# A change to a kernel

A Trainium2 kernel in raw Bass. Each change is traced through the code before it is run; then its result is given, and at the end why.

## The inputs

The reference program's inputs, by name, type and shape:

~~~text
x: float32 [4096, 256]
src: int32 [65536]
dst: int32 [65536]
edge_attr_16: float32 [65536, 16]
edge_weight: float32 [65536]
L0_gnn_vn_emb0: float32 [256]
L0_gnn_We: float32 [5, 16, 256]
L0_gnn_be: float32 [5, 256]
L0_gnn_W1: float32 [5, 256, 512]
L0_gnn_b1: float32 [5, 512]
L0_gnn_W2: float32 [5, 512, 256]
L0_gnn_b2: float32 [5, 256]
L0_gnn_bn_g: float32 [5, 256]
L0_gnn_bn_b: float32 [5, 256]
L0_gnn_bn_m: float32 [5, 256]
L0_gnn_bn_v: float32 [5, 256]
L0_gnn_Wv1: float32 [4, 256, 256]
L0_gnn_bv1: float32 [4, 256]
L0_gnn_vn_g: float32 [4, 256]
L0_gnn_vn_b: float32 [4, 256]
L0_gnn_vn_m: float32 [4, 256]
L0_gnn_vn_v: float32 [4, 256]
L0_gnn_Wv2: float32 [4, 256, 256]
L0_gnn_bv2: float32 [4, 256]
L1_gnn_W_rel: float32 [256, 256]
L1_gnn_b_rel: float32 [256]
L1_gnn_W_root: float32 [256, 256]
L1_gnn_gamma: float32 [256]
L1_gnn_beta: float32 [256]
L2_gnn_W: float32 [256, 256]
L2_gnn_att_src: float32 [8, 32]
L2_gnn_att_dst: float32 [8, 32]
L2_gnn_bias: float32 [256]
L3_gnn_W1: float32 [256, 256]
L3_gnn_b1: float32 [256]
L3_gnn_W2: float32 [256, 256]
L3_gnn_b2: float32 [256]
L3_gnn_W3: float32 [256, 256]
L3_gnn_b3: float32 [256]
~~~

## The kernel

This version passes the check below. Parts that the changes do not touch are left out, as marked.

~~~python
import numpy as np
import concourse.bass as bass
from concourse import mybir
from contextlib import ExitStack
F32 = mybir.dt.float32
I32 = mybir.dt.int32
ALU = mybir.AluOpType
ACT = mybir.ActivationFunctionType
AX = mybir.AxisListType
P = 128
N = 4096
D = 256
E = 65536
FE = 16
L = 5
DH = 2 * D
HEADS = 8
C = D // HEADS
NB = N // P
NT = E // P
U = 8
NO = NT // U
OB = 4
NG = NO // OB
RING = OB * U
# ... lines 26 to 28 left out
GW = D + HEADS
AW = D + HEADS + 1
# ... lines 31 to 34 left out
PLAIN, MESSAGE, WEIGHTED = range(3)
def build(nc, x, src, dst, edge_attr, edge_weight, vn_emb0, We, be, W1, b1, W2, b2, bn_g, bn_b, bn_m, bn_v,
# ... lines 37 to 39 left out
    with ctx:
# ... lines 41 to 44 left out
        def sem(name):
            return ctx.enter_context(nc.semaphore(name))
# ... lines 47 to 51 left out
        H = sb("H", [P, NB * D])
        AGG = sb("AGG", [P, NB * AW])
        Y = sb("Y", [P, NB * D])
# ... lines 55 to 58 left out
        S = sb("S", [P, U, P])
# ... lines 60 to 64 left out
        ident = sb("ident", [P, P])
        ident_b = sb("ident_b", [P, P], BF16)
        ones = sb("ones", [P, P])
# ... lines 68 to 71 left out
        w1_sb = sb("w1_sb", [P, 2, DH])
        w2_sb = sb("w2_sb", [P, 4, D])
        wa_sb = sb("wa_sb", [P, 2, D])
        wb_sb = sb("wb_sb", [P, 2, D])
        b1_col = sb("b1_col", [P, 4])
        rows = sb("rows", [P, 5, D])
        bias_row = sb("bias_row", [P, D])
        scale_row = sb("scale_row", [P, D])
        be_row = sb("be_row", [P, D])
        vn = sb("vn", [P, D])
        tin = sb("tin", [P, 2, D])
        tT = sb("tT", [P, 2, 2 * P])
        tT2 = sb("tT2", [P, 2, 2 * P])
        hT = sb("hT", [P, 2, DH])
        tab = sb("tab", [P, 2, GW])
# ... lines 87 to 96 left out
        a_src = sb("a_src", [P, NB, HEADS])
        a_dst = sb("a_dst", [P, NB, HEADS])
# ... lines 99 to 116 left out
        psE = pb("psE", [P, 4 * 512])
        psAT = pb("psAT", [P, 2 * 512])
        psA = psAT[:, 0:512]
        psT = psAT[:, 512:1024]
        psO = pb("psO", [P, 512])
        psV = pb("psV", [P, 512])
# ... lines 123 to 143 left out
        t_copied = sem("t_copied")
        hid_done = sem("hid_done")
        hid_relu = sem("hid_relu")
        o_done = sem("o_done")
        o_used = sem("o_used")
        tab_ready = sem("tab_ready")
        stored = [sem("stored0"), sem("stored1")]
# ... lines 151 to 170 left out
        def flat(ap):
            return ap.rearrange("p a b -> p (a b)")
        def copied(o, i):
            return nc.vector.tensor_scalar(o, i, 1.0, None, ALU.mult)
        def row_bcast(ap):
            return ap.partition_broadcast(P)
        def span_of(eng, h):
            v = eng.value_load(span_row[0:1, bass.ds(2 * h, 1)], min_val=NB, max_val=NB * NB + NB - 1)
            lo = nc.s_assert_within(v & (NB - 1), 0, NB - 1,
                                    skip_runtime_bounds_check_because="the low bits")
            cnt = nc.s_assert_within(v >> (NB.bit_length() - 1), 1, NB,
                                     skip_runtime_bounds_check_because="1 to NB blocks")
            return eng.snap(lo), eng.snap(cnt)
        def units(eng, lo, cnt, unit):
            unit(lo, True)
            with eng.If(cnt > 1):
                with eng.Fori(1, cnt) as j:
                    unit(nc.s_assert_within(lo + j, 0, NB - 1,
                                            skip_runtime_bounds_check_because="lo + cnt <= NB") if lo is not None
# ... lines 190 to 197 left out
        def next_indices(act, k, i, ob):
            for q in range(U * ob, U * ob + U):
                act.wait_ge(gathered[q], 16 * (NG * k + i + 1))
            nc.scalar.copy(idx[:, U * ob:U * ob + U],
                           src_i[:, bass.ds(nc.s_assert_within(
                               (i + 1) & (NG - 1), 0, NG - 1,
                               skip_runtime_bounds_check_because="the low bits") * RING + U * ob, U)]
                           ).then_inc(idx_ready, 1)
        def gather_rows(pool, k, table, gw):
            with pool.Fori(0, NG) as i:
                for ob in range(OB):
                    pool.wait_ge(octet_free, NO * k + OB * i + 1 + ob)
                    pool.wait_ge(idx_ready, NO * k + OB * i + ob + 1)
                    pool.sem_inc(idx_seen, 1)
                    for q in range(U * ob, U * ob + U):
# ... lines 213 to 219 stand in the diff
                    seen = loads(sp) if loads else None
                    if kind == MESSAGE:
                        with sp.Fori(0, NG) as i:
                            for ob in range(OB):
                                o = NO * l + OB * i + ob
                                sp.wait_ge(encoded, U * (o + 1))
                                sp.dma_start(stk[:, ob, :], stack_table[bass.ds((OB * i + ob) * P, P), :]
                                             ).then_inc(stk_in[ob], 16)
                    if seen:
                        seen(sp)
                @block.gpsimd
                def _(pool):
                    gather_rows(pool, k, node_table, D)
                @block.tensor
                def _(pe):
                    if first_work:
                        first_work[0](pe)
                    def encode(i, ob):
                        o = NO * l + OB * i + ob
                        pe.wait_ge(stk_in[ob], 16 * (NG * l + i + 1))
# ... lines 240 to 247 left out
                    with pe.Fori(0, NG) as i:
                        for ob in range(OB):
# ... lines 250 to 257 left out
                            def unit(_, first):
                                c = pe.snap(npe)
                                pe.wait_ge(unit_added, c + 2 * U)
                                for u in range(U):
                                    q = U * ob + u
                                    if first:
                                        if kind in (MESSAGE, WEIGHTED):
                                            pe.wait_ge(message, NT * k + U * h + u + 1)
                                        else:
                                            pe.wait_ge(gathered[q], 16 * (NG * k + i + 1))
                                    if u % 4 == 0:
                                        pe.wait_ge(onehot_ready, c + u + 4)
                                    ins = nc.tensor.matmul(psA[:, 0:D], S[:, u, :], ring[:, q, 0:D],
                                                           start=(u == 0), stop=(u == U - 1))
                                    if u % 4 == 3:
                                        ins.then_inc(onehot_used, 4)
# ... lines 274 to 279 stand in the diff
                        first_work[1](act)
                    with act.Fori(0, NG) as i:
                        for ob in range(OB):
                            for q in range(U * ob, U * ob + U):
                                if kind == MESSAGE:
                                    act.wait_ge(pre_added, NT * l + RING * i + q + U + 1)
                                    nc.scalar.activation(ring[:, q, 0:D], ring[:, q, 0:D], ACT.Relu
                                                         ).then_inc(message, 1)
                                if kind == WEIGHTED:
                                    act.wait_ge(gathered[q], 16 * (NG * k + i + 1))
                                    nc.scalar.activation(ring[:, q, 0:D], ring[:, q, 0:D], ACT.Copy,
# ... lines 291 to 296 stand in the diff
                    nc.vector.memset(psA[:, 0:D], 0.0)
                    dve.reg_mov(last_blk, 0)
                    dve.drain()
                    if first_work:
                        first_work[2](dve)
                    if first_dve:
                        first_dve(dve)
                    def add_sums():
                        b = nc.s_assert_within(dve.snap(last_blk), 0, NB - 1,
                                               skip_runtime_bounds_check_because="a unit's block")
                        a = AGG[:, bass.ds(b * AW, D)]
                        return nc.vector.tensor_tensor(a, a, psA[:, 0:D], ALU.add)
                    with dve.Fori(0, NG) as i:
                        for ob in range(OB):
# ... lines 311 to 313 left out
                            def messages():
                                for u in range(U):
                                    q = U * ob + u
                                    dve.wait_ge(gathered[q], 16 * (NG * k + i + 1))
                                    if u == 0:
                                        dve.wait_ge(encoded, U * o + U + OB * U)
                                    nc.vector.tensor_tensor(ring[:, q, 0:D], ring[:, q, 0:D],
                                                            psE[:, D * u:D * u + D], ALU.add).then_inc(pre_added, 1)
                            def unit(blk, first):
                                c = dve.snap(nd)
                                if first and kind == MESSAGE:
                                    messages()
                                one_hots(dve, h, blk, c, 0)
                                dve.wait_ge(onehot_used, c + U)
                                dve.wait_ge(unit_added, c + U)
                                add_sums().then_inc(unit_added, U)
                                one_hots(dve, h, blk, c, 1)
# ... lines 331 to 336 stand in the diff
                    add_sums()
        def max_pass(k):
            with nc.Block() as block:
                @block.gpsimd
                def _(pool):
                    with pool.Fori(0, NG) as i:
                        for g in range(GR):
                            pool.wait_ge(scoresT, GR * i + g + 1)
                            pool.wait_ge(idx_ready, NO * k + OB * i + OB // GR * (g + 1))
                            pool.sem_inc(idx_seen, 1)
                            for q in range(MT * g, MT * g + MT):
                                nc.gpsimd.indirect_dma_start(
                                    gs[:, HEADS * q:HEADS * q + HEADS], None, score_table,
                                    bass.IndirectOffsetOnAxis(ap=idx[:, q:q + 1], axis=0)).then_inc(gathered[q], 16)
                @block.tensor
                def _(pe):
                    with pe.Fori(0, NG) as i:
                        for g in range(GR):
                            n = GR * i + g
                            for q in range(MT * g, MT * g + MT):
                                pe.wait_ge(gathered[q], 16 * (NG * k + i + 1))
                            pe.wait_ge(d16_ready, n + 1)
                            nc.tensor.transpose(psE[:, 0:P], gs[:, P * g:P * g + P], ident[:, :])
                            nc.tensor.transpose(psE[:, 512:512 + P], d16[:, :], ident[:, :]).then_inc(scoresT, 1)
                            pe.wait_ge(runs_ready, n + 1)
                            nc.tensor.transpose(psE[:, 1024:1024 + P], run[:, :], ident[:, :])
                            nc.tensor.transpose(psE[:, 1536:1536 + P], last[:, :], ident[:, :]).then_inc(runsT, 1)
# ... lines 364 to 382 left out
                def _(act):
                    with act.Fori(0, NG) as i:
                        for ob in range(OB):
                            next_indices(act, k, i, ob)
                @block.vector
                def _(dve):
# ... lines 389 to 398 left out
                    def merge_last(c, signal=True):
# ... lines 400 to 411 left out
                        a = am[:, bass.ds(nc.s_assert_within(
                            dve.snap(last_blk), 0, NB - 1,
                            skip_runtime_bounds_check_because="a unit's block") * HEADS, HEADS)]
                        nc.vector.tensor_tensor(a, a, cmax[:, :], ALU.max)
                        dve.drain()
                    with dve.Fori(0, 2 * NG if GR == 2 else NG) as n:
# ... lines 418 to 450 left out
                        nc.vector.tensor_tensor(run[:, :], run[:, :], last[:, :], ALU.mult).then_inc(runs_ready, 1)
# ... lines 452 to 470 left out
        def attend_pass(k, loads):
# ... lines 472 to 478 left out
            def sums_bank(eng, c):
                start = nc.s_assert_within((c & U) * (512 // U), 0, 512,
                                           skip_runtime_bounds_check_because="0 or 512")
# ... lines 482 to 496 left out
            with nc.Block() as block:
                @block.sync
                def _(sp):
                    loads(sp)
                @block.gpsimd
                def _(pool):
                    gather_rows(pool, k, att_table, GW)
                @block.tensor
                def _(pe):
# ... lines 506 to 546 left out
                    with pe.Fori(0, NG) as i:
                        for ob in range(OB):
                            h = OB * i + ob
                            def sums(c, first, u0, u1):
                                bank = sums_bank(pe, c)
                                for u in range(u0, u1):
                                    if first:
                                        pe.wait_ge(weighed, U * h + u + 1)
                                    elif u % 4 == 0:
                                        pe.wait_ge(b_made, pe.snap(nx_pe) + u + 4)
                                    ins = nc.tensor.matmul(bank, S_of[ob if first else OB][:, u, :],
                                                           ring[:, U * ob + u, 0:AW],
                                                           start=(u == 0), stop=(u == U - 1))
                                    if u % 4 == 3:
                                        ins.then_inc(b_used, 4)
# ... lines 562 to 578 left out
                def _(act):
                    act.reg_mov(na_act, 0)
                    def look_up(i, ob):
                        h = OB * i + ob
                        cnt = act.value_load(span_row[0:1, bass.ds(2 * h + 1, 1)], min_val=1, max_val=NB)
                        def unit(_, first):
                            c = act.snap(na_act)
                            for g in range(2):
                                act.wait_ge(a_turned, c + U + 4 * g + 4)
                                act.wait_ge(a_found, c + 4 * g + 4)
                                nc.scalar.copy(ST[:, 512 * g:512 * g + 512], turnedS[g]).then_inc(a_copied, 4)
                            act.reg_add(na_act, na_act, U)
                        units(act, None, cnt, unit)
                    def exp(i, ob):
                        act.wait_ge(logits, OB * i + ob + 1)
                        nc.scalar.activation(ring[:, U * ob:U * ob + U, D:GW], al[:, :, :], ACT.Exp).then_inc(exps, 1)
# ... lines 595 to 603 left out
                def _(dve):
# ... lines 605 to 635 left out
                    def exponents(i, ob):
                        h = OB * i + ob
                        r = slice(U * ob, U * ob + U)
                        for q in range(U * ob, U * ob + U):
                            dve.wait_ge(gathered[q], 16 * (NG * k + i + 1))
# ... lines 641 to 649 left out
                        nc.vector.tensor_tensor(al[:, :, :], al[:, :, :], found[:, :, HEADS:2 * HEADS],
                                                ALU.subtract).then_inc(logits, 1)
# ... lines 652 to 656 left out
                    with dve.Fori(0, NG) as i:
                        for ob in range(OB):
                            h = OB * i + ob
                            dve.wait_ge(exps, h + 1)
                            for u in range(U):
                                q = U * ob + u
                                hv = ring[:, q, 0:D].rearrange("p (h c) -> p h c", h=HEADS)
                                nc.vector.tensor_tensor(
                                    hv, hv, ring[:, q, D:GW].unsqueeze(2).to_broadcast([P, HEADS, C]),
                                    ALU.mult).then_inc(weighed, 1)
# ... lines 667 to 673 left out
                            def again(j, second):
                                b = in_range(hi - j)
                                for g in range(2):
                                    dve.wait_ge(b_used, dve.snap(nb_dve) + U + (0 if second else 4 * g + 4))
# ... lines 678 to 688 left out
        def staged(eng, *stages):
            ramp = max(2, (len(stages) + 1) // 2 * 2)
            for b in range(ramp):
                for s, stage in enumerate(stages):
                    if b >= s:
                        stage(b - s, (b - s) % 2, (b - s) // 2)
            with eng.Fori(ramp // 2, NB // 2) as j:
                for q in range(2):
                    for s, stage in enumerate(stages):
                        stage(2 * j + (q - s), (q - s) % 2, j + (q - s) // 2)
            for b in range(NB, NB + ramp):
                for s, stage in enumerate(stages):
# ... lines 701 to 710 stand in the diff
                return NB * m + b + 1
            def rest(b, q, hb):
                pass
            with nc.Block() as block:
                @block.sync
                def _(sp):
                    if loads:
                        loads(sp)
                    def put(b, q, hb):
                        sp.wait_ge(tab_ready, NB * st + b + 1)
                        store(sp, b, q).then_inc(stored[q], 16)
                    if store:
                        staged(sp, put)
                        for q in range(2):
                            sp.wait_ge(stored[q], 16 * ((NB // 2) * (st + 1) + 1))
                        sp.sem_inc(loads_seen, 1)
                @block.gpsimd
                def _(pool):
                    def add(b, q, hb):
                        pool.wait_ge(o_used, ready(b))
                        pool.wait_ge(stored[q], 16 * ((NB // 2) * st + hb + 1))
                        pool_post(pool, b, q).then_inc(tab_ready, 1)
                    if pool_post:
                        staged(pool, add)
                @block.vector
                def _(dve):
                    def before(b, q, hb):
                        dve.wait_ge(t_done, free(b))
# ... lines 739 to 749 stand in the diff
                        staged(dve, before, rest, after)
                @block.tensor
                def _(pe):
                    def turn(b, q, hb):
                        pe.wait_ge(t_in, ready(b))
                        pe.wait_ge(t_copied, free(b))
# ... lines 756 to 765 stand in the diff
                        pe.wait_ge(hid_relu, free(b))
                        for j in range(4):
                            for f in range(2):
                                ins = nc.tensor.matmul(psE[:, 512 * q + P * j:512 * q + P * j + P],
                                                       w1_sb[:, f, P * j:P * j + P], tT[:, q, P * f:P * f + P],
                                                       start=(f == 0), stop=(f == 1))
                        ins.then_inc(hid_done, 1)
                    def result(b, q, hb):
# ... lines 774 to 800 stand in the diff
                        for j in range(4):
                            ins = nc.scalar.activation(hT[:, q, P * j:P * j + P],
# ... lines 803 to 810 stand in the diff
            with nc.Block() as block:
                @block.vector
                def _(dve):
                    for step in steps:
                        step()
                        dve.drain()
        def on_scalar(steps):
            with nc.Block() as block:
                @block.scalar
                def _(act):
                    for step in steps:
                        step()
                        act.drain()
        def on_tensor(steps):
            with nc.Block() as block:
                @block.tensor
                def _(pe):
                    for step in steps:
                        step()
        def blk(t, b, w=D, pitch=D):
            return t[:, bass.ds(b * pitch, w)] if not isinstance(b, int) else t[:, b * pitch:b * pitch + w]
        def whole(t, w=D, pitch=D):
            return t[:, 0:NB * pitch].rearrange("p (b f) -> p b f", f=pitch)[:, :, 0:w]
        def over(row, nb=NB):
            return row.unsqueeze(1).to_broadcast([P, nb, D])
        def dma_block(*copies):
            with nc.Block() as block:
                @block.sync
                def _(sp):
                    copy_in(sp, block_copied, block_count, *copies)
        block_copied = sem("block_copied")
        block_count = [0]
        def copy_in(sp, s, count, *copies):
            for o, i in copies:
                sp.dma_start(o, i).then_inc(s, 16)
            count[0] += 16 * len(copies)
            sp.wait_ge(s, count[0])
# ... lines 848 to 854 left out
        with nc.Block() as block:
            @block.sync
            def _(sp):
                sp.dma_start(AGG[:, 0:NO * P].rearrange("p (h v) -> p h v", v=P),
                             edge_attr.rearrange("(h p u) f -> p h (u f)", p=P, u=U)).then_inc(features_in, 16)
                sp.dma_start(whole(H), x.rearrange("(b p) f -> p b f", p=P)).then_inc(x_in, 16)
        iota_t = Y[:, 0:P].bitcast(I32)
        start_t = Y[:, P:P + NB].bitcast(I32)
        with nc.Block() as block:
            @block.gpsimd
            def _(pool):
                nc.gpsimd.iota(iota_t, pattern=[[1, P]], base=0, channel_multiplier=0)
                nc.gpsimd.iota(start_t, pattern=[[P, NB]], base=0, channel_multiplier=0)
                nc.gpsimd.iota(iota_i[:, :], pattern=[[1, P]], base=0, channel_multiplier=-1)
            @block.tensor
            def _(pe):
                pe.reg_mov(npe, 0)
                pe.sem_inc(octet_free, OB)
                pe.sem_inc(onehot_used, U)
                pe.sem_inc(encoded, OB * U)
                pe.sem_inc(unit_added, U)
                pe.sem_inc(pre_added, U)
                pe.sem_inc(scoresT, GR)
                for s in (a_turned, a_copied, a_found, b_used, b_used, b_added):
                    pe.sem_inc(s, U)
                pe.sem_inc(stored[0], 16)
                pe.sem_inc(stored[1], 16)
                for s in (t_in, t_done, t_copied, hid_done, hid_relu, o_done, o_used):
                    pe.sem_inc(s, 2)
            @block.vector
            def _(dve):
                dve.reg_mov(nd, 0)
                nc.vector.memset(ones[:, :], 1.0)
                nc.vector.memset(eps[:, :], EPS)
                nc.vector.memset(ring[:, :, AW - 1:AW], 1.0)
                nc.vector.tensor_copy(dst_f[:, :], dst_i[:, :])
                nc.vector.tensor_copy(idx[:, :], src_i[:, 0:RING]).then_inc(idx_ready, OB)
# ... lines 892 to 932 left out
            def _(pool):
                nc.gpsimd.iota(iota_i[:, 0:1], pattern=[[0, 1]], base=0, channel_multiplier=1)
        slot = small2[:, 0:1]
        on_vector([
# ... lines 937 to 942 left out
            step for s_ in range(3, PARTS) for step in (
                lambda s_=s_: nc.vector.tensor_scalar(small2[:, 1:2], slot, float(s_), None, ALU.is_equal),
                lambda s_=s_: nc.vector.tensor_tensor(wpart[:, s_ % 3:s_ % 3 + 1], wpart[:, s_ % 3:s_ % 3 + 1],
# ... lines 946 to 961 left out
        with nc.Block() as block:
            @block.gpsimd
            def _(pool):
                pool.wait_ge(x_in, 16)
                nc.gpsimd.tensor_tensor(whole(H), whole(H), over(vn[:, :]), ALU.add)
                pool.drain()
                nc.gpsimd.tensor_tensor(whole(Y), whole(H), over(be_row[:, :]), ALU.add)
                pool.drain()
                pool.dma_start(node_view, whole(Y)).then_inc(first_table, 16)
                pool.wait_ge(first_table, 16)
# ... lines 972 to 996 left out
            def _(pe):
                for h in range(NO):
                    pe.wait_ge(stk_made, h + 1)
                    pe.wait_ge(stk_high, h + 1)
                    if h >= 2:
                        pe.wait_ge(stk_copied, h - 1)
                    for u in range(U):
                        ins = nc.tensor.transpose(turned_b[h % 2][:, P * u:P * u + P],
                                                  nats[h % 2][:, P * u:P * u + P], ident_b[:, :])
                    ins.then_inc(stk_turned, 1)
# ... lines 1007 to 1022 left out
            def _(sp):
                for h in range(NO):
                    sp.wait_ge(stk_copied, h + 1)
                    sp.dma_start(stack_table[P * h:P * h + P, :], stk[:, h % OB, :]).then_inc(stk_out[h % OB], 16)
                for q in range(OB):
                    sp.wait_ge(stk_out[q], 16 * (NO // OB))
# ... lines 1029 to 1038 left out
            def _(sp):
                load_we(sp, 0)
# ... lines 1041 to 1050 left out
        def layer(l, last_layer):
# ... lines 1052 to 1100 left out
            def first_dve(dve):
# ... lines 1102 to 1131 left out
                nc.vector.tensor_tensor(vtin, psV[:, 0:D], vn[:, :], ALU.add).then_inc(vn_dve, 1)
                dve.wait_ge(vn_pe, VPE * l + 2)
                nc.vector.tensor_scalar(vtT, psT[:, 0:D], 1.0, None, ALU.mult).then_inc(vn_dve, 1)
# ... lines 1135 to 1139 left out
                nc.vector.tensor_scalar(vtT, psT[:, 0:D], 1.0, None, ALU.mult).then_inc(vn_dve, 1)
# ... lines 1141 to 1144 left out
            def pre(dve, b, q):
                return nc.vector.tensor_tensor(tin[:, q, :], blk(H, b), blk(AGG, b, D, agg_pitch), ALU.add)
            def post(dve, b, q):
# ... lines 1148 to 1165 left out
            def store(sp, b, q):
                return sp.dma_start(node_rows(b), tab[:, q, 0:D])
            if last_layer:
                node_phase(l, pre, post, hidden=True, loads=lambda sp: sp.dma_start(
                    whole(Y), x.rearrange("(b p) f -> p b f", p=P)).then_inc(residual_in, 16))
            else:
                node_phase(l, pre, post, hidden=True, store=store, st=l, pool_post=table_rows,
                           loads=lambda sp: load_we(sp, l + 1))
# ... lines 1174 to 1180 left out
        tin2 = sb("tin2", [P, 2, D])
# ... lines 1182 to 1188 left out
        def layer_norm(store=None):
# ... lines 1190 to 1209 left out
                def _(act):
                    act.wait_ge(aggregated, n + 1)
                    nc.scalar.activation(rstd[:, :], mv[:, :, 1:2].rearrange("p b o -> p (b o)"),
                                         ACT.Sqrt, bias=eps[:, 0:1]).then_inc(root_ready, 1)
                    act.wait_ge(norm_ready, n + 1)
                    for b in range(1, NB, 2):
                        nc.scalar.activation(H[:, D * b:D * b + D], AGG[:, AW * b:AW * b + D], ACT.Identity,
                                             bias=shift[:, b:b + 1], scale=rstd[:, b:b + 1]
                                             ).then_inc(norm_done_act, 1)
                @block.sync
                def _(sp):
                    if store:
                        for c in range(4):
                            sp.wait_ge(norm_done, half * n + half // 4 * (c + 1))
                            sp.wait_ge(norm_done_act, half * n + half // 4 * (c + 1))
                            b = NB // 4 * c
                            sp.dma_start(store[:, b:b + NB // 4, :], whole(H)[:, b:b + NB // 4, :]
                                         ).then_inc(norm_stored, 16)
                        norms_stored[0] += 4 * 16
                        sp.wait_ge(norm_stored, norms_stored[0])
        norm_done_act = sem("norm_done_act")
        norms_stored = [0]
        def on_both(*steps, stats_too=False):
            cut = 21
            with nc.Block() as block:
                @block.vector
                def _(dve):
                    for step in steps:
                        step(nc.vector, 0, cut)
                        dve.drain()
                    if stats_too:
                        for b in range(cut):
                            block_stats(b)
                        dve.wait_ge(pool_rows, both_count[0] + 1)
                        for b in range(cut, NB):
                            block_stats(b)
                @block.gpsimd
                def _(pool):
                    for step in steps:
                        step(nc.gpsimd, cut, NB)
                        pool.drain()
                    pool.sem_inc(pool_rows, 1)
            both_count[0] += 1
        pool_rows = sem("pool_rows")
        both_count = [0]
# ... lines 1255 to 1307 stand in the diff
                   lambda: nc.vector.tensor_tensor(scale_row[:, :], scale_row[:, :], rows[:, 0, :], ALU.mult)])
        def relu(e, b0, b1):
            return e.tensor_scalar(sums(b0, b1), sums(b0, b1), 0.0, None, ALU.max)
        def add_h(e, b0, b1):
            return e.tensor_tensor(sums(b0, b1), sums(b0, b1), rows_of(H, b0, b1), ALU.add)
        def relu_add(e, b0, b1):
            if e is nc.vector:
                return e.scalar_tensor_tensor(sums(b0, b1), sums(b0, b1), 0.0, rows_of(H, b0, b1), ALU.max, ALU.add)
            relu(e, b0, b1)
            e.drain()
            return add_h(e, b0, b1)
        on_both(lambda e, b0, b1: e.tensor_tensor(sums(b0, b1), sums(b0, b1), over(scale_row[:, :], b1 - b0),
                                                  ALU.mult),
# ... lines 1321 to 1350 stand in the diff
        both = stk_f[:, 8 * P:8 * P + NB * 2 * HEADS].rearrange("p (b h) -> p b h", b=NB)
        W2 = 2 * HEADS
        on_vector([
            lambda: nc.vector.tensor_tensor(aM, aM, aD, ALU.add),
            lambda: nc.vector.scalar_tensor_tensor(aM, aM, 0.2, aM, ALU.mult, ALU.max),
            lambda: nc.vector.tensor_copy(both[:, :, 0:HEADS], a_dst[:, :, :]),
            lambda: nc.vector.tensor_copy(both[:, :, HEADS:2 * HEADS], a_max[:, :, :]),
            lambda: nc.vector.tensor_copy(tgt[:, :, 0:W2], both),
            lambda: nc.vector.tensor_tensor(both, both, tgt[:, :, 0:W2], ALU.subtract),
# ... lines 1360 to 1372 left out
        count = AGG[:, 0:NB * AW].rearrange("p (b f) -> p b f", f=AW)[:, :, AW - 1:AW]
# ... lines 1374 to 1396 left out
        def pre_conv(n):
            def pre(dve, b, q):
# ... lines 1399 to 1415 left out
        for n in range(3):
            node_phase(L + 2 + n, pre_conv(n) if n else pre_h, post_conv, store=store_conv, st=L + n,
                       pool_post=table_conv, weights=(wa_sb, wb_sb, wa_sb)[n])
            edge_pass(PLAIN, L + 3 + n, first_dve=add_bias if n == 2 else None,
                      loads=third_weights if n == 0 else None)
# ... lines 1421 to 1445 left out
~~~

## The check

Each version is built for the chip and then run in the instruction-level simulator with its race detector on. The run must end, and the outputs must be finite and agree with the reference within bounds. A version can fail by a data race, a semaphore race, a deadlock, NaN or inf, wrong values, a read of memory that it has not written, or a refusal by the build. The simulator fills memory that was never written with NaN and refuses most reads of bytes that still belong to an earlier tile.

## Change 1, to the kernel above

~~~diff
--- before.py
+++ after.py
@@ -213,7 +213,7 @@
                         nc.gpsimd.indirect_dma_start(
                             ring[:, q, 0:gw], None, table,
                             bass.IndirectOffsetOnAxis(ap=idx[:, q:q + 1], axis=0)).then_inc(gathered[q], 16)
-        def edge_pass(kind, k, l=0, loads=None, first_work=None, first_dve=None):
+        def edge_pass(kind, k, l=0, loads=None, first_work=None, first_dve=None, side=None):
             with nc.Block() as block:
                 @block.sync
                 def _(sp):
@@ -274,6 +274,8 @@
                                 pe.reg_add(npe, npe, U)
                             units(pe, None, cnt, unit)
                             pe.drain().then_inc(octet_free, 1)
+                            if side:
+                                side[0](pe, i, ob)
                 @block.scalar
                 def _(act):
                     if first_work:
@@ -291,6 +293,8 @@
                                                          scale=weight[:, bass.ds(RING * i + q, 1)]
                                                          ).then_inc(message, 1)
                             next_indices(act, k, i, ob)
+                            if side:
+                                side[1](act, i, ob)
                 @block.vector
                 def _(dve):
                     nc.vector.memset(AGG[:, :], 0.0)
@@ -331,6 +335,8 @@
                                 dve.reg_mov(last_blk, blk)
                                 dve.reg_add(nd, nd, U)
                             units(dve, lo, cnt, unit)
+                            if side:
+                                side[2](dve, i, ob)
                     c = dve.snap(nd)
                     dve.wait_ge(onehot_used, c + U)
                     dve.wait_ge(unit_added, c + U)
@@ -701,10 +707,10 @@
                     if b - s < NB:
                         stage(b - s, (b - s) % 2, (b - s) // 2)
         turned = (psT, psV)
-        def result_of(q):
-            return psE[:, 512 * (2 + q):512 * (2 + q) + D]
-        def node_phase(m, pre, post, hidden=False, second=False, store=None, st=0, pool_post=None,
-                       loads=None, weights=wa_sb):
+        def result_of(q, width=D):
+            return psE[:, 512 * (2 + q):512 * (2 + q) + width]
+        def node_phase(m, pre, post, hidden=False, store=None, st=0, pool_post=None,
+                       loads=None, weights=wa_sb, width=D, act_table=None, sum_rows=None):
             def ready(b):
                 return NB * m + b + 3
             def free(b):
@@ -739,11 +745,9 @@
                         pre(dve, b, q).then_inc(t_in, 1)
                     def after(b, q, hb):
                         dve.wait_ge(o_done, ready(b))
-                        if store and not pool_post:
+                        if act_table:
                             dve.wait_ge(stored[q], 16 * ((NB // 2) * st + hb + 1))
                         post(dve, b, q).then_inc(o_used, 1)
-                        if store and not pool_post:
-                            dve.drain().then_inc(tab_ready, 1)
                     if hidden:
                         staged(dve, before, rest, rest, after)
                     else:
@@ -756,10 +760,6 @@
                         for f in range(2):
                             ins = nc.tensor.transpose(turned[q][:, P * f:P * f + P],
                                                       tin[:, q, P * f:P * f + P], ident[:, :])
-                        if second:
-                            for f in range(2):
-                                ins = nc.tensor.transpose(turned[q][:, D + P * f:D + P * f + P],
-                                                          tin2[:, q, P * f:P * f + P], ident[:, :])
                         ins.then_inc(t_done, 1)
                     def hid(b, q, hb):
                         pe.wait_ge(t_copied, ready(b))
@@ -774,27 +774,27 @@
                         pe.wait_ge(hid_relu if hidden else t_copied, ready(b))
                         pe.wait_ge(o_used, free(b))
                         terms = ([(hT[:, q, P * j:P * j + P], w2_sb[:, j, :]) for j in range(4)] if hidden else
-                                 [(tT[:, q, P * f:P * f + P], weights[:, f, :]) for f in range(2)])
-                        if second:
-                            terms += [(tT2[:, q, P * f:P * f + P], wb_sb[:, f, :]) for f in range(2)]
+                                 [(tT[:, q, P * f:P * f + P], weights[:, f, 0:width]) for f in range(2)])
                         for n, (a, w) in enumerate(terms):
-                            ins = nc.tensor.matmul(result_of(q), a, w,
+                            ins = nc.tensor.matmul(result_of(q, width), a, w,
                                                    start=(n == 0), stop=(n == len(terms) - 1))
                         ins.then_inc(o_done, 1)
+                    def add_rows(b, q, hb):
+                        pe.wait_ge(o_used, ready(b))
+                        nc.tensor.matmul(psA[:, 0:D], ones[:, :], sum_rows(b),
+                                         start=(isinstance(b, int) and b == 0),
+                                         stop=(isinstance(b, int) and b == NB - 1))
                     if hidden:
                         staged(pe, turn, hid, result)
                     else:
-                        staged(pe, turn, result)
+                        staged(pe, turn, result, *([rest, add_rows] if sum_rows else []))
                         pe.sem_inc(hid_done, NB)
                 @block.scalar
                 def _(act):
                     def copy(b, q, hb):
                         act.wait_ge(t_done, ready(b))
                         act.wait_ge(hid_done if hidden else o_done, free(b))
-                        ins = nc.scalar.copy(tT[:, q, :], turned[q][:, 0:D])
-                        if second:
-                            ins = nc.scalar.copy(tT2[:, q, :], turned[q][:, D:2 * D])
-                        ins.then_inc(t_copied, 1)
+                        nc.scalar.copy(tT[:, q, :], turned[q][:, 0:D]).then_inc(t_copied, 1)
                     def relu(b, q, hb):
                         act.wait_ge(hid_done, ready(b))
                         act.wait_ge(o_done, free(b))
@@ -803,8 +803,13 @@
                                                        psE[:, 512 * q + P * j:512 * q + P * j + P],
                                                        ACT.Relu, bias=b1_col[:, j:j + 1])
                         ins.then_inc(hid_relu, 1)
+                    def table(b, q, hb):
+                        act.wait_ge(o_used, ready(b))
+                        act_table(act, b, q).then_inc(tab_ready, 1)
                     if hidden:
                         staged(act, copy, relu)
+                    elif act_table:
+                        staged(act, copy, rest, rest, table)
                     else:
                         staged(act, copy)
         def on_vector(steps):
@@ -1255,53 +1260,131 @@
         layer_norm(node_view)
         def col_w(w):
             return w.rearrange("(f p) n -> p f n", p=P)
+        wg = hT[:, :, 0:GW + HEADS]
+        att_rows = tT2[:, :, :]
+        weights_in, weights_turned, weights_copied = sem("weights_in"), sem("weights_turned"), sem("weights_copied")
+        root_in, root_turned, root_copied = sem("root_in"), sem("root_turned"), sem("root_copied")
+        root_done, root_used = sem("root_done"), sem("root_used")
+        attention_in = sem("attention_in")
         def second_loads(sp):
-            copy_in(sp, block_copied, block_count, (w1_sb[:, :, 0:D], col_w(W_rel)),
-                    (w1_sb[:, :, D:2 * D], col_w(W_root)),
-                    (bias_row[:, :], row_bcast(b_rel)), (rows[:, 0, :], row_bcast(gamma)),
-                    (rows[:, 1, :], row_bcast(beta)))
-        edge_pass(WEIGHTED, L, 0, second_loads)
-        on_tensor([(lambda s=s, f=f, g=g: nc.tensor.transpose(
-            psE[:, 1024 * s + 512 * f + P * g:1024 * s + 512 * f + P * g + P],
-            w1_sb[:, g, D * s + P * f:D * s + P * f + P], ident[:, :]))
-            for s in range(2) for f in range(2) for g in range(2)])
-        on_vector([(lambda s=s, f=f: nc.vector.tensor_copy((wa_sb, wb_sb)[s][:, f, :],
-                                                           psE[:, 1024 * s + 512 * f:1024 * s + 512 * f + D]))
-                   for s in range(2) for f in range(2)])
+            for o, i in ((w1_sb[:, :, 0:D], col_w(W_rel)), (w1_sb[:, :, D:2 * D], col_w(W_root)),
+                         (bias_row[:, :], row_bcast(b_rel))):
+                sp.dma_start(o, i).then_inc(weights_in, 16)
+            for o, i in ((rows[:, 0, :], row_bcast(gamma)), (rows[:, 1, :], row_bcast(beta)),
+                         (rows[:, 2, :], row_bcast(gat_bias)), (hT[:, :, 0:D], col_w(gat_W)),
+                         (att_rows[:, 0, :], row_bcast(att_src.rearrange("h c -> (h c)"))),
+                         (att_rows[:, 1, :], row_bcast(att_dst.rearrange("h c -> (h c)")))):
+                sp.dma_start(o, i).then_inc(attention_in, 16)
+            sp.wait_ge(weights_in, 16 * 3)
+            sp.wait_ge(attention_in, 16 * 6)
+        def turned_weight(s_, f):
+            return psE[:, 1024 * s_ + 512 * f:1024 * s_ + 512 * f + D]
+        def turn_weights(pe):
+            pe.wait_ge(weights_in, 16 * 3)
+            for s_ in range(2):
+                for f in range(2):
+                    for g in range(2):
+                        ins = nc.tensor.transpose(turned_weight(s_, f)[:, P * g:P * g + P],
+                                                  w1_sb[:, g, D * s_ + P * f:D * s_ + P * f + P], ident[:, :])
+            ins.then_inc(weights_turned, 1)
+        def copy_weights(dve):
+            dve.wait_ge(weights_in, 16 * 3)
+            dve.wait_ge(weights_turned, 1)
+            for s_ in range(2):
+                for f in range(2):
+                    ins = nc.vector.tensor_copy((wa_sb, wb_sb)[s_][:, f, :], turned_weight(s_, f))
+            ins.then_inc(weights_copied, 1)
+        def pair(t, i):
+            return t[:, bass.ds(nc.s_assert_within(i & (NG - 1), 0, NG - 1,
+                                                   skip_runtime_bounds_check_because="the low bits") * (2 * D), 2 * D)]
+        def root_start(act):
+            for t in (root_copied, root_done, root_used):
+                act.sem_inc(t, 1)
+            nc.scalar.copy(flat(tin[:, :, :]), H[:, 0:2 * D]).then_inc(root_in, 1)
+        def root_pe(pe, i, ob):
+            if ob == 0:
+                pe.wait_ge(root_in, i + 1)
+                pe.wait_ge(root_copied, i + 1)
+                for q in range(2):
+                    for f in range(2):
+                        ins = nc.tensor.transpose(psT[:, D * q + P * f:D * q + P * f + P],
+                                                  tin[:, q, P * f:P * f + P], ident[:, :])
+                ins.then_inc(root_turned, 1)
+            if ob == 2:
+                pe.wait_ge(weights_copied, 1)
+                pe.wait_ge(root_copied, i + 2)
+                pe.wait_ge(root_used, i + 1)
+                for q in range(2):
+                    for f in range(2):
+                        ins = nc.tensor.matmul(psO[:, D * q:D * q + D], tT[:, q, P * f:P * f + P], wb_sb[:, f, :],
+                                               start=(f == 0), stop=(f == 1))
+                ins.then_inc(root_done, 1)
+        def root_act(act, i, ob):
+            if ob == 1:
+                act.wait_ge(root_turned, i + 1)
+                act.wait_ge(root_done, i + 1)
+                nc.scalar.copy(flat(tT[:, :, :]), psT[:, 0:2 * D]).then_inc(root_copied, 1)
+            if ob == 3:
+                nc.scalar.copy(flat(tin[:, :, :]), pair(H, i + 1)).then_inc(root_in, 1)
+        def root_dve(dve, i, ob):
+            if ob == 3:
+                dve.wait_ge(root_done, i + 2)
+                nc.vector.tensor_tensor(pair(Y, i).rearrange("p (b f) -> p b f", f=D),
+                                        psO[:, 0:2 * D].rearrange("p (b f) -> p b f", f=D),
+                                        over(bias_row[:, :], 2), ALU.add).then_inc(root_used, 1)
+        edge_pass(WEIGHTED, L, 0, second_loads,
+                  (turn_weights, root_start, copy_weights),
+                  side=(root_pe, root_act, root_dve))
         def pre_second(dve, b, q):
-            copied(tin2[:, q, :], blk(H, b))
-            dve.drain()
             return copied(tin[:, q, :], blk(AGG, b, D, AW))
         def to_agg(dve, b, q):
-            return nc.vector.tensor_tensor(blk(AGG, b, D, AW), result_of(q), bias_row[:, :], ALU.add)
-        def column_sums(t, pitch):
-            cut = 21
-            count = column_parts[0] = column_parts[0] + 1
-            with nc.Block() as block:
-                @block.vector
-                def _(dve):
-                    nc.vector.tensor_reduce(tin2[:, 0, :], whole(t, D, pitch)[:, 0:cut, :].rearrange("p b f -> p f b"),
-                                            AX.X, ALU.add).then_inc(part_summed, 1)
-                @block.tensor
-                def _(pe):
-                    for b in range(cut, NB):
-                        nc.tensor.matmul(psV[:, 0:D], ones[:, :], t[:, pitch * b:pitch * b + D],
-                                         start=(b == cut), stop=False)
-                    pe.wait_ge(part_summed, count)
-                    nc.tensor.matmul(psV[:, 0:D], ones[:, :], tin2[:, 0, :], start=False, stop=True)
-        part_summed = sem("part_summed")
-        column_parts = [0]
-        node_phase(L, pre_second, to_agg, second=True)
-        column_sums(AGG, AW)
+            return nc.vector.tensor_tensor(blk(AGG, b, D, AW), result_of(q), blk(Y, b), ALU.add)
+        node_phase(L, pre_second, to_agg, sum_rows=lambda b: blk(AGG, b, D, AW))
+        squares_pool, squares_dve, squared = sem("squares_pool"), sem("squares_dve"), sem("squared")
         def rows_of(t, b0, b1, pitch=D):
             return whole(t, D, pitch)[:, b0:b1, :]
         def sums(b0, b1):
             return rows_of(AGG, b0, b1, AW)
-        on_vector([lambda: nc.vector.tensor_scalar(scale_row[:, :], psV[:, 0:D], 1.0 / N, None, ALU.mult)])
-        on_both(lambda e, b0, b1: e.tensor_tensor(sums(b0, b1), sums(b0, b1), over(scale_row[:, :], b1 - b0),
-                                                  ALU.subtract),
-                lambda e, b0, b1: e.tensor_tensor(rows_of(Y, b0, b1), sums(b0, b1), sums(b0, b1), ALU.mult))
-        column_sums(Y, D)
+        on_vector([lambda: nc.vector.tensor_scalar(scale_row[:, :], psA[:, 0:D], 1.0 / N, None, ALU.mult)])
+        GRP = 2
+        pool_groups = [g for g in range(NB // GRP) if g % 3 == 2]
+        dve_groups = [g for g in range(NB // GRP) if g % 3 != 2]
+        with nc.Block() as block:
+            @block.vector
+            def _(dve):
+                for g in dve_groups:
+                    r = sums(GRP * g, GRP * g + GRP)
+                    nc.vector.tensor_tensor(r, r, over(scale_row[:, :], GRP), ALU.subtract).then_inc(squares_dve, 1)
+                prod = tin2[:, :, :]
+                for r, scores in ((0, D), (1, D + HEADS)):
+                    nc.vector.tensor_tensor(prod, hT[:, :, 0:D], att_rows[:, r:r + 1, :].to_broadcast([P, 2, D]),
+                                            ALU.mult)
+                    dve.drain()
+                    for f in range(2):
+                        nc.vector.tensor_reduce(hT[:, f, scores:scores + HEADS],
+                                                prod[:, f, :].rearrange("p (h c) -> p h c", h=HEADS), AX.X, ALU.add)
+                    dve.drain()
+            @block.gpsimd
+            def _(pool):
+                for g in pool_groups:
+                    r = sums(GRP * g, GRP * g + GRP)
+                    nc.gpsimd.tensor_tensor(r, r, over(scale_row[:, :], GRP), ALU.subtract).then_inc(squares_pool, 1)
+            @block.scalar
+            def _(act):
+                for g in range(NB // GRP):
+                    if g in pool_groups:
+                        act.wait_ge(squares_pool, pool_groups.index(g) + 1)
+                    else:
+                        act.wait_ge(squares_dve, dve_groups.index(g) + 1)
+                    nc.scalar.activation(rows_of(Y, GRP * g, GRP * g + GRP), sums(GRP * g, GRP * g + GRP), ACT.Square
+                                         ).then_inc(squared, 1)
+            @block.tensor
+            def _(pe):
+                for b in range(NB):
+                    if b % GRP == 0:
+                        pe.wait_ge(squared, b // GRP + 1)
+                    nc.tensor.matmul(psV[:, 0:D], ones[:, :], Y[:, D * b:D * b + D],
+                                     start=(b == 0), stop=(b == NB - 1))
         on_scalar([lambda: nc.scalar.activation(scale_row[:, :], psV[:, 0:D], ACT.Sqrt, bias=eps[:, 0:1],
                                                 scale=1.0 / N)])
         on_vector([lambda: nc.vector.reciprocal(scale_row[:, :], scale_row[:, :]),
@@ -1321,30 +1404,21 @@
                 lambda e, b0, b1: e.tensor_tensor(sums(b0, b1), sums(b0, b1), over(rows[:, 1, :], b1 - b0), ALU.add),
                 relu_add, relu_add, stats_too=True)
         layer_norm()
-        dma_block((wa_sb[:, :, :], col_w(gat_W)), (rows[:, 0, :], row_bcast(att_src.rearrange("h c -> (h c)"))),
-                  (rows[:, 1, :], row_bcast(att_dst.rearrange("h c -> (h c)"))), (rows[:, 2, :], row_bcast(gat_bias)))
         def pre_h(dve, b, q):
             return copied(tin[:, q, :], blk(H, b))
         def post_att(dve, b, q):
-            y = blk(Y, b)
-            copied(y, result_of(q))
-            dve.drain()
-            nc.vector.tensor_tensor(tin2[:, :, :], y.unsqueeze(1).to_broadcast([P, 2, D]), rows[:, 0:2, :], ALU.mult)
-            dve.drain()
-            for r, scores in ((0, a_src), (1, a_dst)):
-                s = flat(scores[:, :, :])
-                ins = nc.vector.tensor_reduce(s[:, bass.ds(b * HEADS, HEADS)] if not isinstance(b, int) else
-                                        s[:, b * HEADS:b * HEADS + HEADS],
-                                        tin2[:, r, :].rearrange("p (h c) -> p h c", h=HEADS), AX.X, ALU.add)
-            return ins
-        def table_att(pool, b, q):
-            nc.gpsimd.tensor_copy(tab[:, q, D:GW], blk(flat(a_src[:, :, :]), b, HEADS, HEADS))
-            pool.drain()
-            return nc.gpsimd.tensor_copy(tab[:, q, 0:D], blk(Y, b))
+            r = result_of(q, GW + HEADS)
+            for n, scores in enumerate((a_src, a_dst)):
+                nc.vector.tensor_copy(blk(flat(scores[:, :, :]), b, HEADS, HEADS),
+                                      r[:, D + HEADS * n:D + HEADS * n + HEADS])
+            return copied(tab[:, q, :], r[:, 0:GW])
+        def table_att(act, b, q):
+            return nc.scalar.copy(blk(Y, b), tab[:, q, 0:D])
         def store_att(sp, b, q):
             t = att_table[bass.ds(b * P, P), :] if not isinstance(b, int) else att_table[b * P:b * P + P, :]
             return sp.dma_start(t, tab[:, q, :])
-        node_phase(L + 1, pre_h, post_att, store=store_att, st=L - 1, pool_post=table_att)
+        node_phase(L + 1, pre_h, post_att, store=store_att, st=L - 1, act_table=table_att, weights=wg,
+                   width=GW + HEADS)
         dma_block((score_table.rearrange("(b p) h -> p b h", p=P), a_src[:, :, :]))
         max_pass(L + 1)
         aS, aD, aM, eS = (flat(t[:, :, :]) for t in (a_src, a_dst, a_max, ex_self))
~~~

### Trace

1. The hunks in order.
 - `edge_pass` gains `side`, called once per octet on PE, ACT and DVE.
 - `result_of` and `node_phase` gain `width`, `act_table` and `sum_rows`, and lose `second`.
 - DVE `after`: the `stored` wait now depends on `act_table`; the drain and `tab_ready` increment go.
 - PE: the second transposes and terms go; `add_rows` accumulates in `psA`.
 - ACT: the `tT2` copy goes; `table` increments `tab_ready`.
 - Second convolution: its weights are turned in `psE` and its root product is computed beside the edge pass through `tin`, `psT`, `tT`, `psO` and `Y`. Attention data load early into `hT`, `tT2` and `rows`. Twelve semaphores are new.
 - Normalisation: the mean comes from `psA`, the squares from ACT, their sum from `psV`. Score columns are put in `hT`.
 - Attention phase: width 272, `tab` filled by DVE, `Y` by ACT.

2. Constants: NO = 64, NG = 16, NB = 32, so one pair of blocks per trip covers all 32. `GW` = 264, `GW + HEADS` = 272, within `DH` = 512. `tT2` is [P,2,256], which fits two attention rows of D = 256. The allocations for these buffers already existed.

3. Are loads seen by their readers? `weights_in` gets three DMAs, 48 in all, and PE and DVE each wait `16 * 3`, the full count, as the Trainium skill's DMA page demands. `bias_row` is among the three, so DVE's later read in `root_dve` is covered by `copy_weights`. `attention_in` reaches 96 and SP waits for that inside the block; the first readers of `hT`, `att_rows` and `rows` are in later blocks.

4. Weight turning: four 256-column regions at 0, 512, 1024 and 1536 of `psE`, one bank each, written by PE, then `weights_turned`. DVE waits it, copies, and increments `weights_copied` on the last copy. WEIGHTED does not run `messages()`, the printed reader of `psE`. PE reads `wb_sb` after `pe.wait_ge(weights_copied, 1)`. Ordered.

5. Root pipeline, trip 0. ACT gives `root_copied`, `root_done`, `root_used` one each, then copies H pair 0 into `tin`, `root_in` = 1. PE at ob 0 waits `root_in` 1 and `root_copied` 1, turns four 128-column parts to `psT`, `root_turned` = 1. ACT at ob 1 waits `root_turned` 1 and `root_done` 1, copies to `tT`, `root_copied` = 2. PE at ob 2 waits 2, then `root_used` 1, writes `psO`, `root_done` = 2. DVE at ob 3 waits 2, adds the bias into Y pair 0, `root_used` = 2. ACT at ob 3 refills `tin` for pair 1, having already waited for the turn.

6. Trip 7: PE needs `root_in` 8, and ACT's ob 3 of trip 6 made 8; `root_copied` 8 says that trip 6's `psT` was read; `root_used` 8 says that trip 6's `psO` was read. ACT's `root_done` 8 says that trip 6's matmuls finished with `tT`. Trip 15: DVE waits 17 and PE's sixteenth increment makes 17; ACT's last copy takes pair `16 & 15` = 0, an unused but legal read. Each reuse has its guard.

7. Could two increments compete for one wait? `root_done` is raised by ACT's `sem_inc` and by PE. PE's first raise follows its wait on `root_in`, which ACT raises after the three `sem_inc` lines, and needs `root_copied` 2 as well. ACT's wait for 1 precedes the copy that lets PE raise to 2. DVE's first `root_used` follows `root_done` 2, hence ACT's seed. No competing increment is found.

8. Could the side waits close a cycle with the edge pass? PE at ob 2 waits for ACT's ob 1, which needs rows of octet (i,1), whose slot was freed by octet (i-1,1), earlier on PE, and the `root_turned` and `root_done` counts, raised earlier too. PE's `octet_free` increment precedes `side[0]`. DVE at ob 3 waits PE's ob 2 side; PE reached that after unit (i,2), for which DVE's part was already issued. PE's side in the next trip needs DVE through `root_used`, one trip behind, and its units need DVE's one-hots and `unit_added`, which follow DVE's ob 3 wait for PE's earlier ob 2 side. No cycle appears.

9. PSUM in that pass: `psA` is 0:512 and `psT` 512:1024 of `psAT`, separate banks. The two `psO` groups share a bank, but group q = 0 ends before q = 1 starts; the skill's PSUM page says that a start clears bits, not data, so the finished sum survives. `root_dve` has one PSUM input, as VectorE requires.

10. `add_rows`: four PE stages give ramp 4. At b = 3 block 0 arrives as an int, so `start` is true; the loop j = 2..15 handles blocks 1 to 28 without flags; the tail reaches 29, 30, 31, and 31 stops. It waits `o_used` at `NB * m + b + 3`, the value after post(b) with seed 2. At PE step t it asks for block t-3, whose `after` ran on DVE at step t-1, before `before(t)`; PE's turn(t) already required that. No hang. `psA` has no other user in this phase, and its reader is in the next block.

11. `to_agg` adds `blk(Y, b)`, written for all 32 blocks in step 5, bias included. The relational term uses `wa_sb`. The sum equals the old two-term product plus bias up to rounding.

12. Squares block: NB // GRP = 16 groups, five on Pool (2, 5, 8, 11, 14), eleven on DVE, disjoint rows. ACT waits the matching count, g = 0 needs `squares_dve` 1, g = 15 needs 11. PE waits `squared` 1 to 16 before reading each pair of Y. `psV` starts at block 0 and stops at 31. Pool touches SBUF only. The score products use `tin2` with a drain before each reduction and before reuse; `hT` columns 256:264 and 264:272 receive src and dst scores. All 272 columns of `wg` are therefore written.

13. Attention phase: the matmul writes 272 columns, in one bank. DVE copies both scores and then `tab`, raising `o_used` on the last. ACT copies `tab` to Y and raises `tab_ready`; SP stores after that. DVE's next write of `tab[q]` waits `stored[q]` at `16 * ((NB // 2) * st + hb + 1)`. That covers the DMA read, and ACT's read too through SP's wait. With st = 4, `tab_ready` starts at 128, four earlier stores of 32 each. ACT's `table(t-3)` follows `copy(t)`; DVE's `after(t-3)` needs the store of block t-5, raised at ACT step t-2, whose copy depends on blocks that DVE has already issued. It progresses.

14. Removed names: every printed store call has `pool_post` or `act_table`, so the dropped drain has no printed user. The removed `dma_block` loaded `wa_sb`, now replaced by `wg`; `rows` 2 still gets `gat_bias`. Whether left-out lines use `hT`, `tT2` or `column_sums` afterwards, and the total of semaphores, cannot be seen.

15. The riskiest new access is the reuse of `psT`, `tT` and `psO` beside the edge pass; it closes with `root_copied`, `root_done` and `root_used` as counted. No certain fault remains, so the forecast is a pass, with the unseen lines as the residue.

Verdict before the run: it passes the check (chance of passing: 77 in 100).

### Result

The version passed the check. It also gave the right result on a Trainium2 chip.

## Why change 1 passed

A near version failed with a data race:

~~~text
PsumBankConflict: PSUM bank conflict (core 0): Activation READ(psE) and the earlier DVE READ(psE) both use PSUM bank 2, partitions 0-31, and nothing orders them: the earlier instruction is DVE instruction #5650 and engine Activation is only synchronized with DVE instructions through #5647.
Prior Instruction I-8480 : DVE TensorScalarPtr out=[dt.float32@Y_set:[[8192, 128], [1, 256]]] in=[dt.float32@psE_set+1024:[[2048, 128], [1, 256]], 1] op0=AluOpType.mult reverse0=False op1=AluOpType.bypass reverse1=False apply_transpose=False is_tensor_scalar_addr=False is_scalar_tensor_tensor=False is_tensor_tensor_scan=False negate_second_output=False  update:S[o_used]++1
[cut]
~~~

From that version to this one:

~~~diff
--- before.py
+++ after.py
@@ -746,4 +746,6 @@
                     def after(b, q, hb):
                         dve.wait_ge(o_done, ready(b))
+                        if act_table:
+                            dve.wait_ge(stored[q], 16 * ((NB // 2) * st + hb + 1))
                         post(dve, b, q).then_inc(o_used, 1)
                     if hidden:
@@ -772,6 +774,4 @@
                         pe.wait_ge(hid_relu if hidden else t_copied, ready(b))
                         pe.wait_ge(o_used, free(b))
-                        if act_table:
-                            pe.wait_ge(tab_ready, NB * st + b - 1)
                         terms = ([(hT[:, q, P * j:P * j + P], w2_sb[:, j, :]) for j in range(4)] if hidden else
                                  [(tT[:, q, P * f:P * f + P], weights[:, f, 0:width]) for f in range(2)])
@@ -805,11 +805,10 @@
                         ins.then_inc(hid_relu, 1)
                     def table(b, q, hb):
-                        act.wait_ge(o_done, ready(b))
-                        act.wait_ge(stored[q], 16 * ((NB // 2) * st + hb + 1))
+                        act.wait_ge(o_used, ready(b))
                         act_table(act, b, q).then_inc(tab_ready, 1)
                     if hidden:
                         staged(act, copy, relu)
                     elif act_table:
-                        staged(act, copy, rest, table)
+                        staged(act, copy, rest, rest, table)
                     else:
                         staged(act, copy)
@@ -1413,7 +1412,7 @@
                 nc.vector.tensor_copy(blk(flat(scores[:, :, :]), b, HEADS, HEADS),
                                       r[:, D + HEADS * n:D + HEADS * n + HEADS])
-            return copied(blk(Y, b), r[:, 0:D])
+            return copied(tab[:, q, :], r[:, 0:GW])
         def table_att(act, b, q):
-            return nc.scalar.copy(tab[:, q, :], result_of(q, GW))
+            return nc.scalar.copy(blk(Y, b), tab[:, q, 0:D])
         def store_att(sp, b, q):
             t = att_table[bass.ds(b * P, P), :] if not isinstance(b, int) else att_table[b * P:b * P + P, :]
~~~

The place most easily broken is the hand-over of each 272-column product in the attention phase. In the near version DVE evacuated it with `copied(blk(Y, b), r[:, 0:D])`, raising `o_used`, while ACT read the same bank through `nc.scalar.copy(tab[:, q, :], result_of(q, GW))` after waiting `o_done` and `stored[q]`, the latter only for an earlier store of that `tab` slot. Both engines were released for the block by the same PE increment, and nothing ordered their reads with each other. The message names this pair: a DVE read of `psE_set+1024` that writes `Y_set` and updates `o_used`, against an Activation read of `psE` in bank 2.

In the passing version only DVE reads `result_of`: `post_att` copies the scores and then `copied(tab[:, q, :], r[:, 0:GW])`. ACT waits `act.wait_ge(o_used, ready(b))` and reads `tab` in SBUF. PE overwrites the bank only after `pe.wait_ge(o_used, free(b))`. As DVE now writes `tab`, the `stored[q]` wait moved into `after`, and `table` sits one stage later.

The deciding rule comes from the message, and the Trainium skill's PSUM page agrees: two engines on one bank and quadrant collide even when both only read. That page reports a status error and wrong data on trn2; the near version's own chip behaviour is not shown here. The passing version also gave the right result on a chip.

The trace in hindsight. The forecast was right. Step 13 decided it: DVE copies scores and `tab`, and ACT takes Y from `tab`; it did not say outright that this leaves DVE the only reader of the `psE` bank.

The order claimed in step 10 can be checked: with `staged(dve, before, rest, after)` block t-3 is stage 2 of step t-1, and `before(t)` belongs to step t, so `after` for that block does come first.

The result settles the doubt of step 14 about left-out uses of `hT`, `tT2` and `column_sums` and the semaphore total.

To carry over. When a change lets a second engine help evacuate a matmul result, check that the two engines' reads of that PSUM bank are ordered with each other, not merely both after the matmul's semaphore.
